# A change to a kernel

A Trainium2 kernel in raw Bass. Each change is traced through the code before it is run; then its result is given, and at the end why.

## The kernel

This version passes the check below. Parts that the changes do not touch are left out, as marked.

~~~python
from contextlib import ExitStack
import concourse.bass as bass
from concourse import mybir
F32 = mybir.dt.float32
I32 = mybir.dt.int32
BF16 = mybir.dt.bfloat16
U32 = mybir.dt.uint32
F32R = mybir.dt.float32r
ALU = mybir.AluOpType
ACT = mybir.ActivationFunctionType
AX = mybir.AxisListType
P = 128
BIG = 1.0e30
EPS = 1e-5
SLOPE = 0.2
def build(nc, x, src, dst, gW, att_src, att_dst, g_bias, gW_res, ln1_g, ln1_b, ln2_g, ln2_b,
          f_w1, f_b1, f_w2, f_b2, Wr, br, ln_g, ln_b, W1, b1, W2, b2, out):
    N, D = x.shape
    HEADS, HD = att_src.shape
    HID = f_w1.shape[1]
    E = Wr.shape[1]
    KC = D // P
    MC = HID // P
    NT = -(-N // P)
    NB = -(-NT // 4)
    EB = 256
    NEB = dst.shape[0] // EB
    WIN = NT + 1
    GS = 8
    NG = -(-(NEB + NT - 1) // GS)
    NSTEP = NG * GS
    NK = -(-NSTEP // P)
    GT = 2 * GS
    HC = HD + 1
    AGG = HEADS * HC
    ROW = AGG + HEADS
    WROW = ROW + HEADS
# ... lines 38 to 40 left out
    CAP = -(-N // SLOT) * SLOT + SLOT
    XROW = D + 1 + E
    NGB = 4
    ctx = ExitStack()
    with ctx:
        pe, dve, act, pool, sp = nc.tensor, nc.vector, nc.scalar, nc.gpsimd, nc.sync
        def sem(name):
            return ctx.enter_context(nc.semaphore(name))
        def dram(name, shape, dt=F32):
            return nc.dram_tensor(name, shape, dt, kind="Internal").ap()
# ... lines 51 to 59 left out
        def rows_of(b):
            return slice(4 * b * P, (4 * b + tiles_of(b)) * P)
        node_table = dram("node_table", [NT * P, ROW])
# ... lines 63 to 68 stand in the diff
        WSZ = KC * HID
        PIECE = 512
        NPIECE = 2 * WSZ // PIECE
        split_w = dram("split_w", [E, 2, 2, P, WSZ])
        bank = [ctx.enter_context(nc.psum_tensor(f"bank{i}", [P, 512], F32)) for i in range(8)]
        def keep(name, shape, dt=F32):
# ... lines 75 to 82 stand in the diff
                     for i in range(2)]
        filled = keep("filled", [P, E])
        wr_sb = keep("wr_sb", [P, KC, E])
# ... lines 86 to 92 left out
        win_mem = keep("win_mem", [P, WIN * WROW])
        win = cut(win_mem, 0, WIN, WROW)
# ... lines 95 to 111 stand in the diff
        o += 2 * KC * 512
        res_st = [part(o + i * 4 * D, 4, D) for i in range(2)]
# ... lines 114 to 118 left out
        att = part(o, 2, D)
        att_tmp = part(o + 2 * D, D)
# ... lines 121 to 130 stand in the diff
        first_w = part(PB0 + 400, NEB)
        iota_b = part(PB0 + 800, 400).bitcast(I32)
        le = part(PB0 + 1200, NEB)
        rows_i = part(PB0 + 1600, NK, EB).bitcast(I32)
# ... lines 135 to 162 stand in the diff
        piece_hi, piece_lo = ([sb1(f"piece_{n}{i}", [P, PIECE], F32R) for i in range(2)] for n in ("hi", "lo"))
        early.close()
        middle = ExitStack()
        def sb2(name, shape, dt=F32):
            return middle.enter_context(nc.sbuf_tensor(name, shape, dt))
# ... lines 168 to 201 left out
        def sb3(name, shape, dt=F32):
            return late.enter_context(nc.sbuf_tensor(name, shape, dt))
# ... lines 204 to 230 left out
        pool_const, dve_const, dve_step, act_step, pool_step = (
            sem(n) for n in ("pool_const", "dve_const", "dve_step", "act_step", "pool_step"))
        x_loaded = [sem(f"x_loaded{i}") for i in range(3)]
        win_set = sem("win_set")
# ... lines 235 to 237 left out
        h_made, h_kept, r_made, res_added = sem("h_made"), sem("h_kept"), sem("r_made"), sem("res_added")
# ... lines 239 to 242 left out
        rows_gathered, new_ready, last_ready = sem("rows_gathered"), sem("new_ready"), sem("last_ready")
        steps_stored = sem("steps_stored")
# ... lines 245 to 260 stand in the diff
        def nodes_sp():
# ... lines 262 to 298 left out
        def step(ins):
            ins.then_inc(dve_step, 1)
            dve_steps[0] += 1
            return dve_steps[0]
        def stats_of(srcs, which):
            stats, mv, _ = norm_bufs[which]
# ... lines 305 to 312 left out
        def normalize(j, to, xt, which):
            _, mv, rstd = norm_bufs[which]
            return dve.tensor_scalar(to, xt, mv[:, j, 0:1], rstd[:, j:j + 1], ALU.subtract, ALU.mult)
        def inverse_root(n, which):
            _, mv, rstd = norm_bufs[which]
            return pool.tensor_tensor(rstd[:, 0:n], mv[:, 0:n, 1], neg_half[:, 0:n], ALU.pow)
# ... lines 319 to 327 stand in the diff
                    t = step(dve.tensor_tensor(att_tmp, Wc[:, k, 0:D], att[:, s, :], ALU.mult))
# ... lines 329 to 379 left out
        def nodes_pool():
            pool.memset(ident[:, :], 0.0).then_inc(pool_const, 1)
            pool.memset(ones[:, :], 1.0).then_inc(pool_const, 1)
            pool.memset(neg_half[:, :], -0.5).then_inc(pool_const, 1)
            pool.wait_ge(pool_const, 1)
            pool.affine_select(out=ident[:, :], in_=ident[:, :], compare_op=ALU.not_equal,
# ... lines 386 to 391 stand in the diff
                    for s in range(2):
# ... lines 393 to 395 left out
        def nodes_pe():
            for i in range(NB + 2):
# ... lines 398 to 417 left out
                        ins.then_inc(r_made, 1)
# ... lines 419 to 425 stand in the diff
                        if i - 1 in COLS:
                            pe.wait_ge(cols_copied, 2 * NK * (COLS.index(i - 1) + 1) - 1 + k)
# ... lines 428 to 431 left out
        def nodes_act():
            for i in range(NB + 2):
# ... lines 434 to 443 left out
                if 1 <= i <= NB:
# ... lines 445 to 449 left out
                    for k in range(KC):
                        act.wait_ge(x_turned, KC * b + k + 1)
                        act.activation(xnT[b % 2][:, k, 0:n * P], bank[k][:, 0:n * P], ACT.Identity,
                                       scale=g1[:, 0, k:k + 1], bias=g1[:, 1, k:k + 1]).then_inc(xnT_ready, 1)
# ... lines 454 to 456 left out
        def prep_sp(i):
# ... lines 458 to 460 left out
            if i == 2:
                with nc.allow_non_contiguous_dma(reason="one element per step"):
                    sp.wait_ge(steps_located, 2)
# ... lines 464 to 470 stand in the diff
                sp.wait_ge(last_ready, 1)
                sp.dma_start(step_last.rearrange("(c p) e -> p c e", p=P), rows_n).then_inc(steps_stored, 16)
        def prep_pool(i):
            if i == 0:
                pool.iota(iota_b[0:1, 0:NEB], pattern=[[1, NEB]], base=0, channel_multiplier=0).then_inc(pool_const, 1)
                pool.iota(kcol[:, :], pattern=[[P, NK]], base=0, channel_multiplier=1).then_inc(pool_const, 1)
            if i == 4:
                pool.wait_ge(steps_located, 1)
                for c in range(NK):
                    at = bass.IndirectOffsetOnAxis(ap=tk_i[:, c:c + 1], axis=0)
                    pool.indirect_dma_start(rows_i[:, c, :], None, dst_rows, at).then_inc(rows_gathered, 16)
                    pool.indirect_dma_start(rows_s[:, c, :].bitcast(I32), None, src_rows, at).then_inc(rows_gathered, 16)
# ... lines 483 to 489 stand in the diff
                    pe.wait_ge(last_ready, 1)
                else:
                    pe.wait_ge(src_as_float, 1)
                for q in range(NK * 2):
# ... lines 494 to 498 left out
                    else:
                        pe.wait_ge(cols_copied, 2 * NK * COLS.index(i) + q - 1)
                    source = {6: src_f[:, c, j * P:(j + 1) * P], 7: rows_d[:, c, 1 + j * P:1 + (j + 1) * P],
                              9: rows_n[:, c, j * P:(j + 1) * P]}[i]
                    pe.transpose(bank[bk][:, 0:P], source, ident[:, :]).then_inc(cols_turned, 1)
# ... lines 504 to 510 stand in the diff
                dve.wait_ge(dve_step, t)
                t = step(dve.memset(first_w[0:1, 0:1], 0.0))
                dve.wait_ge(dve_step, t)
                dve.tensor_tensor(first_w[0:1, :], first_w[0:1, :], iota_b[0:1, 0:NEB], ALU.add).then_inc(firsts_ready, 1)
# ... lines 515 to 537 left out
            if i == 3:
                wr = win_row[:, :].rearrange("o (g k) -> o g k", k=GS)
                dve.wait_ge(prep_loaded, 32)
# ... lines 541 to 546 stand in the diff
                    t = step(dve.tensor_tensor(win_word[:, :], win_word[:, :], win_delta[:, :, k], ALU.bitwise_or))
                    dve.wait_ge(dve_step, t)
            if i == 5:
                dve.wait_ge(rows_gathered, 16 * 2 * NK)
                t = step(dve.memset(rows_d[:, :, :], -1.0e6))
                dve.wait_ge(dve_step, t)
                for c in range(NK):
# ... lines 554 to 559 stand in the diff
                dve.tensor_scalar(rows_n, rows_n, -BIG, None, ALU.mult).then_inc(new_ready, 1)
            if i in COLS:
                target = {6: src_col, 7: dst_col, 9: last_col}[i]
                for q in range(NK * 2):
                    c, j, bk = q // 2, q % 2, q % 2
# ... lines 565 to 583 stand in the diff
            return range(N_PIECES * g // (NG - 2), N_PIECES * (g + 1) // (NG - 2)) if 0 <= g < NG - 2 else range(0)
# ... lines 585 to 587 left out
        def load_piece(i):
            e, which, q = piece_at(i)
            columns = (HID, D)[which]
            whole, part = (1, columns // PIECE) if columns >= PIECE else (PIECE // columns, 1)
            at, width = q // part * whole, min(columns, PIECE)
            if i >= 2:
                sp.wait_ge(piece_low, i - 1)
            sp.dma_start(piece_full[i % 2][:, :].rearrange("p (k c) -> p k c", k=whole),
                         W_pieces[which][e][:, at:at + whole, q % part * width:(q % part + 1) * width]).then_inc(piece_loaded[i % 2], 16)
        def store_piece(i):
            e, which, q = piece_at(i)
            sp.wait_ge(piece_high, i + 1)
# ... lines 600 to 620 stand in the diff
            pool.wait_ge(residual_written[0], 16 * ((NB + 1) // 2))
            pool.wait_ge(residual_written[1], 16 * (NB // 2))
            pool.wait_ge(h_kept, NT)
# ... lines 624 to 631 left out
        def edges_sp():
# ... lines 633 to 635 left out
            with nc.allow_non_contiguous_dma(reason="small vectors, one element per partition"):
# ... lines 637 to 639 left out
                for e in range(E):
# ... lines 641 to 866 stand in the diff
                        dve.wait_ge(cand_turned, n)
# ... lines 868 to 897 stand in the diff
        x1_written = [sem(f"x1_written{i}") for i in range(2)]
# ... lines 899 to 1162 left out
            def v(ins):
                dve.wait_ge(dve_step, step(ins))
# ... lines 1165 to 1342 left out
        def experts_sp():
# ... lines 1344 to 1347 left out
            sp.dma_start(sums[NT * P:, :].rearrange("(p i) c -> p i c", i=2), filling[:, :, 0:D]).then_inc(filled_sp, 16)
            sp.dma_start(expert_rows[E * CAP:, :].rearrange("(p i) c -> p i c", i=2), filling).then_inc(filled_sp, 16)
# ... lines 1350 to 1356 stand in the diff
                row[j] = sp.value_load(slot_i[0:1, 1, j:j + 1], min_val=0, max_val=E * CAP)
# ... lines 1358 to 1397 left out
            def v(ins):
                dve.wait_ge(dve_step, step(ins))
# ... lines 1400 to 1610 left out
~~~

## The check

Each version is built for the chip and then run in the instruction-level simulator with its race detector on. The run must end, and the outputs must be finite and agree with the reference within bounds. A version can fail by a data race, a semaphore race, a deadlock, NaN or inf, wrong values, a read of memory that it has not written, or a refusal by the build. The simulator fills memory that was never written with NaN and refuses most reads of bytes that still belong to an earlier tile. The race detector takes semaphore waits and drains, with what follows from them, as order. Queue order serves between TensorE's matmuls and transposes, except in the row-tile case below; on another engine it does not order a compute instruction's write after an earlier compute instruction's read, whatever the distance. It also counts as data races, when nothing orders them, two engines on one PSUM bank and 32-partition quadrant, reads included; two matmuls from different row tiles of one tiling mode into one bank and quadrant; and two Pool instructions in which different Q7 cores both read or both write the same 16 partitions, the cores being counted from each operand's start partition. A wait on an engine's compute instruction covers its earlier compute instructions. Most reads of SBUF or PSUM bytes last written under another tensor's name are refused, padding included.

## Change 1, to the kernel above

~~~diff
--- before.py
+++ after.py
@@ -63,6 +63,8 @@
         residual = dram("residual", [NT * P, D])
         step_new = dram("step_new", [NK * P, EB])
         step_last = dram("step_last", [NK * P, EB])
+        step_dst = dram("step_dst", [NK * P, EB], BF16)
+        step_same = dram("step_same", [NG, HEADS, GS])
         sums = dram("sums", [NT * P + SLOT, D])
         expert_rows = dram("expert_rows", [E * CAP + SLOT, XROW])
         step_win = dram("step_win", [NK * P, 1], I32)
@@ -75,8 +77,6 @@
             return ctx.enter_context(nc.sbuf_tensor(name, shape, dt))
         ident = keep("ident", [P, P])
         iota_row = keep("iota_row", [P, P])
-        iota16 = keep("iota16", [P, P], BF16)
-        ident16 = keep("ident16", [P, P], BF16)
         ones = keep("ones", [P, P])
         neg_half = keep("neg_half", [P, 8])
         norm_bufs = [[keep(f"{name}{i}", shape) for name, shape in (("stats", [P, 4, 6]), ("mv", [P, 4, 2]), ("rstd", [P, 4]))]
@@ -95,17 +95,18 @@
         early = ExitStack()
         def sb1(name, shape, dt=F32):
             return early.enter_context(nc.sbuf_tensor(name, shape, dt))
+        NOH = 3
         OH0 = NGB * GT * ROW
-        OT0 = OH0 + 2 * GT * P
-        edge_mem = sb1("edge_mem", [P, OT0 + 2 * GT * P])
+        OT0 = OH0 + NOH * GT * P
+        DR0 = OT0 + 2 * GT * P
+        END = DR0 + GT * P
+        edge_mem = sb1("edge_mem", [P, END])
         def part(offset, *shape):
             return cut(edge_mem, offset, *shape)
-        def half_part(offset):
-            return part(offset, GT * P // 2).bitcast(BF16).rearrange("p (t n) -> p t n", n=P)
         gath = [part(i * GT * ROW, GT, ROW) for i in range(NGB)]
-        onehot = [part(OH0 + i * GT * P, GT, P) for i in range(2)]
-        onehot16 = [half_part(OT0 + i * GT * P // 2) for i in range(2)]
-        onehot_t = [half_part(OT0 + (2 + i) * GT * P // 2) for i in range(2)]
+        onehot = [part(OH0 + i * GT * P, GT, P) for i in range(NOH)]
+        onehot_t = [part(OT0 + i * GT * P, GT * P) for i in range(2)]
+        dst_row = [part(DR0 + i * GT * P // 2, GT * P // 2).bitcast(BF16) for i in range(2)]
         xs = [part(i * 4 * D, 4, D) for i in range(3)]
         o = 12 * D
         xnT = [part(o + i * KC * 512, KC, 512) for i in range(2)]
@@ -121,10 +122,10 @@
         bias_b = part(o + 3 * D, D)
         src_col = sb1("src_col", [P, NK * P, 2], I32)
         dst_col = sb1("dst_col", [P, NK * P, 2])
-        last_col = sb1("last_col", [P, NK * P, 2])
-        win_row = sb1("win_row", [1, NSTEP], I32)
-        win_delta = sb1("win_delta", [1, NG, GS], I32)
+        last_col = sb1("last_col", [P, NK * P, 2], BF16)
         win_word = sb1("win_word", [1, NG], I32)
+        node_id = sb1("node_id", [P, 1])
+        node_id_i = sb1("node_id_i", [P, 1], I32)
         g1 = sb1("g1", [P, 2, KC])
         PB0 = OH0
         first = part(PB0, NEB).bitcast(I32)
@@ -135,28 +136,30 @@
         rows_s = part(PB0 + 1600 + NK * EB, NK, EB)
         rows_d = part(PB0 + 1600 + 2 * NK * EB, NK, EB + 2)
         rows_n = part(PB0 + 1600 + 3 * NK * EB + 16, NK, EB)
-        assert PB0 + 1600 + 4 * NK * EB + 16 <= OT0 + 2 * GT * P
+        rows_16 = part(PB0 + 1600 + 4 * NK * EB + 16, NK * EB // 2).bitcast(BF16).rearrange("p (c e) -> p c e", e=EB)
+        o = PB0 + 1600 + 4 * NK * EB + 16 + NK * EB // 2
+        win_row, win_delta = part(o, NSTEP)[0:1, :].bitcast(I32), part(o + NSTEP, NG, GS)[0:1, :, :].bitcast(I32)
+        same_row = part(o + 2 * NSTEP, NG, GS)[0:1, :, :]
+        assert o + 3 * NSTEP <= END - P
         src_f = rows_i[:, :, :].bitcast(F32)
         count = sb1("count", [P, 4 * 5])
         kf, tf, wf = count[:, 0:NK], count[:, NK:2 * NK], count[:, 2 * NK:3 * NK]
         kcol = sb1("kcol", [P, NK], I32)
         tk_i = sb1("tk_i", [P, NK], I32)
         wk_i = sb1("wk_i", [P, NK], I32)
-        iota_i = part(OT0 + 2 * GT * P - P, P).bitcast(I32)
+        iota_i = part(END - P, P).bitcast(I32)
         seg_new = [sb1(f"seg_new{i}", [HEADS * GS, EB]) for i in range(2)]
         seg_last = [sb1(f"seg_last{i}", [HEADS * GS, EB]) for i in range(2)]
         seg_max = sb1("seg_max", [HEADS * GS, EB])
         asrc = sb1("asrc", [P, 2, GS, HEADS])
-        cand = sb1("cand", [P, 3, 2, GS, HEADS + 1], BF16)
-        cand_rest = sb1("cand_rest", [P, 2, GS, HEADS])
-        old = sb1("old", [P, GS, 2 * HEADS])
-        newm = sb1("newm", [P, GS, HEADS])
-        nodeval = sb1("nodeval", [P, GS, 2 * HEADS])
-        parts = sb1("parts", [P, 3, GS, 2 * HEADS], BF16)
-        rest = sb1("rest", [P, GS, 2 * HEADS])
-        shift0 = sb1("shift0", [P, GS, HEADS])
+        cand = sb1("cand", [P, 2, GS, HEADS + 1])
+        same = [sb1(f"same{i}", [P, HEADS * GS]) for i in range(2)]
         absent = sb1("absent", [P, GS])
-        scale = [sb1(f"scale{i}", [P, GS, HEADS]) for i in range(2)]
+        newm, topped, before, shift0 = (sb1(n, [P, HEADS * GS]) for n in ("newm", "topped", "before", "shift0"))
+        run = sb1("run", [P, 2, HEADS * GS + 1])
+        summit = sb1("summit", [P, 2, HEADS * GS])
+        nodeval = [sb1(f"nodeval{i}", [P, 2, HEADS, GS]) for i in range(2)]
+        scale = [sb1(f"scale{i}", [P, HEADS, GS]) for i in range(2)]
         score = sb1("score", [P, GT, HEADS])
         wgt = sb1("wgt", [P, GT, HEADS])
         piece_full = [sb1(f"piece_full{i}", [P, PIECE]) for i in range(2)]
@@ -245,16 +248,18 @@
         cols_turned, cols_copied, src_as_float = sem("cols_turned"), sem("cols_copied"), sem("src_as_float")
         gathered = [sem(f"gathered{i}") for i in range(NGB)]
         seg_loaded = [sem(f"seg_loaded{i}") for i in range(2)]
-        oh_ready, oh_turned, oht_ready, oh_wide = sem("oh_ready"), sem("oh_turned"), sem("oht_ready"), sem("oh_wide")
-        asrc_ready, asrc_turned = sem("asrc_ready"), sem("asrc_turned")
-        scanned, masked = sem("scanned"), sem("masked")
-        cand_turned, cand_high, cand_left, cand_middle, cand_split = (
-            sem(n) for n in ("cand_turned", "cand_high", "cand_left", "cand_middle", "cand_split"))
-        maxima_made, maxima_read = sem("maxima_made"), sem("maxima_read")
-        scale_taken, scale_ready, parts_ready = sem("scale_taken"), sem("scale_ready"), sem("parts_ready")
+        rows_spread = [sem(f"rows_spread{i}") for i in range(2)]
+        oh_ready, oht_ready, asrc_ready, asrc_turned = (
+            sem(n) for n in ("oh_ready", "oht_ready", "asrc_ready", "asrc_turned"))
+        scanned, masked, cand_turned, cand_ready = (sem(n) for n in ("scanned", "masked", "cand_turned", "cand_ready"))
+        maxima_made, maxima_read, maxima_kept, nodes_taken = (
+            sem(n) for n in ("maxima_made", "maxima_read", "maxima_kept", "nodes_taken"))
+        running_ready, nodeval_ready, scale_taken, scale_ready = (
+            sem(n) for n in ("running_ready", "nodeval_ready", "scale_taken", "scale_ready"))
         edge_vals, scored, weights_ready, weighted = sem("edge_vals"), sem("scored"), sem("weights_ready"), sem("weighted")
         summed, added = sem("summed"), sem("added")
-        edge_setup = sem("edge_setup")
+        edge_setup, same_ready, same_stored, dst_ready = (
+            sem(n) for n in ("edge_setup", "same_ready", "same_stored", "dst_ready"))
         piece_loaded, piece_stored = ([sem(f"{n}{i}") for i in range(2)] for n in ("piece_loaded", "piece_stored"))
         piece_high, piece_low = sem("piece_high"), sem("piece_low")
         n_const = 2 * KC + 5
@@ -319,9 +324,8 @@
         def nodes_dve():
             dve.wait_ge(pool_const, 5)
             dve.tensor_copy(iota_row[:, :], iota_i).then_inc(dve_const, 1)
-            dve.tensor_copy(iota16[:, :], iota_i).then_inc(dve_const, 1)
-            dve.wait_ge(pool_const, 7)
-            dve.tensor_copy(ident16[:, :], ident[:, :]).then_inc(dve_const, 1)
+            dve.wait_ge(pool_const, 8)
+            dve.tensor_copy(node_id[:, :], node_id_i[:, :]).then_inc(dve_const, 1)
             dve.wait_ge(const_loaded, 16 * n_const)
             for k in range(KC):
                 for s in range(2):
@@ -386,6 +390,7 @@
                                fill=1.0, base=0, pattern=[[-1, P]], channel_multiplier=1).then_inc(pool_const, 1)
             pool.iota(iota_i, pattern=[[1, P]], base=0, channel_multiplier=0).then_inc(pool_const, 1)
             pool.iota(fill_id[:, :], pattern=[[1, 2]], base=NT * P, channel_multiplier=2).then_inc(pool_const, 1)
+            pool.iota(node_id_i[:, :], pattern=[[0, 1]], base=0, channel_multiplier=1).then_inc(pool_const, 1)
             pool.iota(slot_number[:, :], pattern=[[1, NS]], base=0, channel_multiplier=0).then_inc(pool_const, 1)
             for i in range(NB + 2):
                 if 1 <= i <= NB:
@@ -419,7 +424,7 @@
                 if 1 <= i <= NB:
                     b = i - 1
                     pe.wait_ge(normed, b + 1)
-                    pe.wait_ge(pool_const, 7)
+                    pe.wait_ge(pool_const, 8)
                     for k in range(KC):
                         if b >= 1:
                             pe.wait_ge(xnT_ready, KC * (b - 1) + k + 1)
@@ -464,7 +469,14 @@
                     sp.dma_start(step_win.rearrange("(c p) o -> p (c o)", p=P), wk_i[:, :]).then_inc(win_stored, 16)
                     sp.wait_ge(win_stored, 16)
                     sp.dma_start(win_row[:, :], step_win[0:NSTEP, :].rearrange("k o -> o k")).then_inc(prep_loaded, 16)
+            if i == 3:
+                with nc.allow_non_contiguous_dma(reason="runs of eight flags, once for each head"):
+                    sp.wait_ge(same_ready, 1)
+                    for h in range(HEADS):
+                        sp.dma_start(step_same[:, h, :].unsqueeze(0), same_row).then_inc(same_stored, 16)
             if i == 5:
+                sp.wait_ge(dst_ready, 1)
+                sp.dma_start(step_dst.rearrange("(c p) e -> p c e", p=P), rows_16).then_inc(steps_stored, 16)
                 sp.wait_ge(new_ready, 1)
                 sp.dma_start(step_new.rearrange("(c p) e -> p c e", p=P), rows_n).then_inc(steps_stored, 16)
             if i == 8:
@@ -483,7 +495,7 @@
         def prep_pe(i):
             if i == 0:
                 pe.wait_ge(firsts_ready, 1)
-                pe.wait_ge(pool_const, 7)
+                pe.wait_ge(pool_const, 8)
                 pe.matmul(bank[7][:, 0:NEB], ones[0:1, :], first_w[0:1, :], start=True, stop=True).then_inc(firsts_spread, 1)
             if i in COLS:
                 if i == 9:
@@ -504,7 +516,7 @@
         def prep_dve(i):
             if i == 0:
                 dve.wait_ge(prep_loaded, 16)
-                dve.wait_ge(pool_const, 9)
+                dve.wait_ge(pool_const, 10)
                 t = step(dve.tensor_single_scalar(first[0:1, :], first[0:1, :], 7, ALU.arith_shift_right))
                 dve.wait_ge(dve_step, t)
                 t = step(dve.tensor_scalar(first_w[0:1, :], first[0:1, :], float(NT - 1), None, ALU.min))
@@ -541,6 +553,11 @@
                 t = step(dve.tensor_tensor(win_delta[:, :, 1:GS], wr[:, :, 1:GS], wr[:, :, 0:1].to_broadcast([1, NG, GS - 1]), ALU.subtract))
                 t = step(dve.tensor_copy(win_word[:, :], wr[:, :, 0]))
                 dve.wait_ge(dve_step, t)
+                t = step(dve.tensor_tensor(same_row[:, :, 1:GS], wr[:, :, 1:GS], wr[:, :, 0:GS - 1], ALU.not_equal))
+                dve.wait_ge(dve_step, t)
+                t = step(dve.memset(same_row[:, :, 0:1], 1.0))
+                dve.wait_ge(dve_step, t)
+                dve.tensor_scalar(same_row[:, :, :], same_row[:, :, :], -BIG, None, ALU.mult).then_inc(same_ready, 1)
                 for k in range(1, GS):
                     t = step(dve.tensor_single_scalar(win_delta[:, :, k], win_delta[:, :, k], 3 + 3 * k, ALU.logical_shift_left))
                     dve.wait_ge(dve_step, t)
@@ -554,6 +571,7 @@
                     t = step(dve.tensor_scalar(rows_d[:, c, 1:EB + 1], rows_i[:, c, :], kf[:, c:c + 1], None, ALU.subtract))
                 dve.wait_ge(dve_step, t)
                 dve.tensor_copy(src_f, rows_s.bitcast(I32)).then_inc(src_as_float, 1)
+                dve.tensor_copy(rows_16, rows_d[:, :, 1:EB + 1]).then_inc(dst_ready, 1)
                 for c in range(NK):
                     t = step(dve.tensor_tensor(rows_n[:, c, :], rows_d[:, c, 1:EB + 1], rows_d[:, c, 0:EB], ALU.not_equal))
                 dve.wait_ge(dve_step, t)
@@ -565,19 +583,15 @@
                     dve.wait_ge(cols_turned, 2 * NK * COLS.index(i) + q + 1)
                     dve.tensor_copy(target[:, c * P:(c + 1) * P, j], bank[bk][:, 0:P]).then_inc(cols_copied, 1)
             if i == 8:
-                dve.wait_ge(steps_stored, 16)
+                dve.wait_ge(steps_stored, 32)
                 for c in range(NK):
                     ins = dve.tensor_tensor(rows_n[:, c, :], rows_d[:, c, 1:EB + 1], rows_d[:, c, 2:EB + 2], ALU.not_equal)
                 ins.then_inc(last_ready, 1)
         b_asrc, b_cand, b_ms, b_edge = bank[0], bank[0], bank[1], bank[2]
+        SUM_BANK = (3, 4, 5, 6, 7)
         n_small = 1 + KC + 3 + 3 * E
         n_table = 16 * NB
         QUART = GT // 4
-        LATE = [(3 * QUART + k, 3 * QUART + k + 1) for k in range(QUART)]
-        PIECES_M = [(0, QUART), (QUART, 2 * QUART), (2 * QUART, 3 * QUART)] + LATE
-        NM = len(PIECES_M)
-        def piece_of(t):
-            return next(m for m, (a, z) in enumerate(PIECES_M) if a <= t < z)
         W_pieces = [w.rearrange("e (k p) c -> e p k c", p=P) for w in (W1, W2)]
         N_PIECES = E * NPIECE
         def pieces_of(g):
@@ -600,21 +614,21 @@
             sp.dma_start(split_w[e, which, 0, :, q * PIECE:(q + 1) * PIECE], piece_hi[i % 2][:, :].bitcast(F32)).then_inc(piece_stored[i % 2], 16)
             sp.wait_ge(piece_low, i + 1)
             sp.dma_start(split_w[e, which, 1, :, q * PIECE:(q + 1) * PIECE], piece_lo[i % 2][:, :].bitcast(F32)).then_inc(piece_stored[i % 2], 16)
-        def pieces_stored(eng, upto):
-            for i in range(2):
-                if (upto + 1 - i) // 2 > 0:
-                    eng.wait_ge(piece_stored[i], 32 * ((upto + 1 - i) // 2))
         def high_piece(i):
             act.wait_ge(piece_loaded[i % 2], 16 * (i // 2 + 1))
             if i >= 2:
                 act.wait_ge(piece_stored[i % 2], 32 * (i // 2))
-                act.wait_ge(piece_low, i - 1)
             act.copy(piece_hi[i % 2][:, :], piece_full[i % 2][:, :]).then_inc(piece_high, 1)
         def low_piece(i):
             dve.wait_ge(piece_high, i + 1)
-            if i >= 2:
-                dve.wait_ge(piece_stored[i % 2], 32 * (i // 2))
             low(dve, piece_lo[i % 2][:, :], piece_full[i % 2][:, :], piece_hi[i % 2][:, :]).then_inc(piece_low, 1)
+        def window(eng, words, g, k):
+            if g not in words:
+                words[g] = eng.value_load(win_word[0:1, g:g + 1], min_val=0, max_val=(1 << 27) - 1)
+            w = words[g] & 63
+            if k:
+                w = w + ((words[g] >> (3 + 3 * k)) & 7)
+            return nc.s_assert_within(w, 0, WIN - 1, skip_runtime_bounds_check_because="a step's window is at most WIN - 1")
         def edges_pool():
             pool.wait_ge(table_written, n_table)
             pool.wait_ge(cols_copied, 2 * NK * 3)
@@ -641,226 +655,201 @@
                     sp.dma_start(epar[:, e, 0:KC], ln_g[e, :].rearrange("(k p) -> p k", p=P)).then_inc(small_loaded, 16)
                     sp.dma_start(epar[:, e, KC:2 * KC], ln_b[e, :].rearrange("(k p) -> p k", p=P)).then_inc(small_loaded, 16)
                     sp.dma_start(epar[:, e, 2 * KC:], b1[e, :].rearrange("(m p) -> p m", p=P)).then_inc(small_loaded, 16)
-            sp.wait_ge(steps_stored, 32)
+            sp.wait_ge(steps_stored, 48)
+            sp.wait_ge(same_stored, 16 * HEADS)
             load_piece(0)
             load_piece(1)
             for g in range(NG):
-                for i in pieces_of(g - 1):
+                for i in pieces_of(g - 2):
                     store_piece(i)
                     if i + 2 < N_PIECES:
                         load_piece(i + 2)
                 if g >= 2:
                     sp.wait_ge(masked, g - 1)
+                    sp.wait_ge(nodeval_ready, g - 1)
+                    sp.wait_ge(oht_ready, g - 1)
                 r = slice(g * GS, (g + 1) * GS)
+                sp.dma_start(dst_row[g % 2], step_dst[r, :].rearrange("k e -> (k e)").unsqueeze(0).to_broadcast([P, GS * EB])).then_inc(rows_spread[g % 2], 16)
+                sp.dma_start(same[g % 2][:, :], step_same[g, :, :].rearrange("h k -> (h k)").unsqueeze(0).to_broadcast([P, HEADS * GS])).then_inc(rows_spread[g % 2], 16)
                 sp.dma_start(seg_new[g % 2][:, :], step_new[r, :].unsqueeze(1).to_broadcast([GS, HEADS, EB])).then_inc(seg_loaded[g % 2], 16)
                 sp.dma_start(seg_last[g % 2][:, :], step_last[r, :].unsqueeze(1).to_broadcast([GS, HEADS, EB])).then_inc(seg_loaded[g % 2], 16)
         def edges_act():
+            words, steps = {}, [0]
+            def step(ins):
+                ins.then_inc(act_step, 1)
+                steps[0] += 1
+                act.wait_ge(act_step, steps[0])
+            def one_hot(n):
+                if n >= NOH:
+                    act.wait_ge(summed, GS * (n - NOH) + GS)
+                for t in range(GT):
+                    k = n * GS + t // 2
+                    ins = act.activation(onehot[n % NOH][:, t, :], iota_row[:, :], ACT.Abs, scale=-1.0, bias=dst_col[:, k, t % 2:t % 2 + 1])
+                step(ins)
+                act.activation(onehot[n % NOH], onehot[n % NOH], ACT.Relu, scale=-1.0, bias=ones[:, 0:1]).then_inc(oh_ready, 1)
+            def one_hot_turned(n):
+                act.wait_ge(rows_spread[n % 2], 32 * (n // 2 + 1))
+                if n >= 2:
+                    act.wait_ge(edge_vals, n - 1)
+                step(act.activation(onehot_t[n % 2], dst_row[n % 2], ACT.Abs, scale=-1.0, bias=node_id[:, :]))
+                act.activation(onehot_t[n % 2], onehot_t[n % 2], ACT.Relu, scale=-1.0, bias=ones[:, 0:1]).then_inc(oht_ready, 1)
+            def keep_maxima(g):
+                act.wait_ge(running_ready, g + 1)
+                for k in range(GS):
+                    ins = act.copy(win[:, window(act, words, g, k), AGG:ROW], run[:, 0, 1:].rearrange("p (h k) -> p h k", k=GS)[:, :, k])
+                ins.then_inc(maxima_kept, 1)
+                act.wait_ge(maxima_kept, g + 1)
+            def take_nodes(n):
+                if n >= 2:
+                    act.wait_ge(edge_vals, n - 1)
+                    act.wait_ge(scale_taken, n - 1)
+                for k in range(GS):
+                    ins = act.copy(nodeval[n % 2][:, :, :, k], win[:, window(act, words, n, k), AGG:WROW].rearrange("p (s h) -> p s h", s=2))
+                ins.then_inc(nodes_taken, 1)
             act.wait_ge(cols_copied, 2 * NK * 3)
-            act.wait_ge(new_ready, 1)
-            act.wait_ge(steps_stored, 32)
+            act.wait_ge(h_kept, NT)
+            act.wait_ge(win_set, 3)
+            act.wait_ge(dve_const, 2)
+            act.wait_ge(steps_stored, 48)
             for g in range(-1, NG + 1):
                 n = g + 1
                 if n < NG:
-                    o16 = onehot16[n % 2]
-                    if n >= 2:
-                        act.wait_ge(maxima_made, n - 1)
-                        act.wait_ge(oh_wide, n - 1)
-                    for t in range(GT):
-                        k = n * GS + t // 2
-                        ins = act.activation(o16[:, t, :], iota16[:, :], ACT.Abs, scale=-1.0, bias=dst_col[:, k, t % 2:t % 2 + 1])
-                    ins.then_inc(act_step, 1)
-                    act.wait_ge(act_step, n + 1)
-                    act.activation(o16, o16, ACT.Relu, scale=-1.0, bias=ones[:, 0:1]).then_inc(oh_ready, 1)
-                    if n >= 2:
-                        act.wait_ge(edge_vals, n - 1)
-                    for q in range(2):
-                        act.wait_ge(oh_turned, 2 * n + q + 1)
-                        act.copy(onehot_t[n % 2][:, q * GT // 2:(q + 1) * GT // 2, :],
-                                 bank[3 + q][:, :].bitcast(BF16).rearrange("p (t n) -> p t n", n=P)).then_inc(oht_ready, 1)
-                    for i in pieces_of(n):
-                        high_piece(i)
                     gb = gath[n % NGB].rearrange("p (k j) c -> p k j c", j=2)
                     act.wait_ge(gathered[n % NGB], 16 * GT * (n // NGB + 1))
                     if n >= 1:
                         act.wait_ge(asrc_turned, n)
                     act.copy(asrc[:, :, :, :], gb[:, :, :, AGG:ROW].rearrange("p k j h -> p j k h")).then_inc(asrc_ready, 1)
+                    one_hot(n)
+                    if n >= 1:
+                        act.wait_ge(maxima_made, n)
+                    act.copy(cand[:, :, :, HEADS:HEADS + 1], last_col[:, n * GS:(n + 1) * GS, :].rearrange("p k j -> p j k").unsqueeze(3))
+                    act.wait_ge(cand_turned, n + 1)
+                    act.copy(cand[:, :, :, 0:HEADS], b_cand[:, EB:EB + P].rearrange("p (j k h) -> p j k h", j=2, k=GS)).then_inc(cand_ready, 1)
+                if 0 <= g < NG:
+                    act.wait_ge(scored, g + 1)
+                    if g >= 1:
+                        act.wait_ge(weighted, 4 * g)
+                    act.activation(wgt[:, :, :], score[:, :, :], ACT.Exp).then_inc(weights_ready, 1)
+                    keep_maxima(g)
+                if n < NG:
+                    take_nodes(n)
                 if 0 <= g < NG:
                     act.wait_ge(scale_taken, g + 1)
                     act.activation(scale[g % 2][:, :, :], scale[g % 2][:, :, :], ACT.Exp).then_inc(scale_ready, 1)
                 if n < NG:
-                    values = b_cand[:, EB:EB + P].rearrange("p (j k h) -> p j k h", j=2, k=GS)
-                    if n >= 1:
-                        act.wait_ge(maxima_made, n)
-                    act.copy(cand[:, 0, :, :, HEADS:HEADS + 1],
-                             last_col[:, n * GS:(n + 1) * GS, :].rearrange("p k j -> p j k").unsqueeze(3))
-                    act.wait_ge(cand_turned, n + 1)
-                    act.copy(cand[:, 0, :, :, 0:HEADS], values).then_inc(cand_high, 1)
-                if 0 <= g < NG:
-                    act.wait_ge(scored, g + 1)
-                    if g >= 1:
-                        act.wait_ge(weighted, NM * g)
-                    act.activation(wgt[:, :, :], score[:, :, :], ACT.Exp).then_inc(weights_ready, 1)
-                if n < NG:
-                    act.wait_ge(cand_left, n + 1)
-                    act.copy(cand[:, 1, :, :, 0:HEADS], cand_rest[:, :, :, :]).then_inc(cand_middle, 1)
-                if 0 <= g < NG:
-                    act.wait_ge(oh_ready, g + 1)
-                    if g >= 2:
-                        act.wait_ge(summed, GS * (g - 2) + GS)
-                    act.copy(onehot[g % 2], onehot16[g % 2]).then_inc(oh_wide, 1)
+                    for i in pieces_of(n):
+                        high_piece(i)
+                    one_hot_turned(n)
         def edges_pe():
             pe.wait_ge(edge_setup, 1)
             pe.wait_ge(cols_copied, 2 * NK * 3)
             pe.wait_ge(res_added, NT)
             pe.wait_ge(h_kept, NT)
             pe.wait_ge(xnT_ready, KC * NB)
-            pe.wait_ge(dve_const, 3)
             for g in range(-1, NG + 1):
                 n = g + 1
-                if g >= 1:
-                    for k in range(GS):
-                        sum_step(g - 1, k)
                 if n < NG:
-                    o16 = onehot16[n % 2]
-                    pe.wait_ge(oh_ready, n + 1)
-                    for q in range(2):
-                        if n >= 1:
-                            pe.wait_ge(oht_ready, 2 * (n - 1) + q + 1)
-                        turned = bank[3 + q][:, :].bitcast(BF16)
-                        for j in range(GT // 2):
-                            ins = pe.transpose(turned[:, j * P:(j + 1) * P], o16[:, q * GT // 2 + j, :], ident16[:, :])
-                        ins.then_inc(oh_turned, 1)
                     pe.wait_ge(asrc_ready, n + 1)
                     if n >= 1:
-                        pe.wait_ge(cand_left, n)
+                        pe.wait_ge(scanned, n)
+                        pe.wait_ge(cand_ready, n)
                     for j in range(2):
                         ins = pe.transpose(b_asrc[0:HEADS * GS, j * P:(j + 1) * P], asrc[:, j, :, :].rearrange("p k h -> p (k h)"), ident[:, :])
                     ins.then_inc(asrc_turned, 1)
+                if g >= 1:
+                    for k in range(GS // 2):
+                        sum_step(g - 1, k)
                 if 0 <= g < NG:
-                    pe.wait_ge(parts_ready, g + 1)
-                    pe.wait_ge(oht_ready, 2 * g + 2)
+                    pe.wait_ge(nodeval_ready, g + 1)
+                    pe.wait_ge(oht_ready, g + 1)
                     if g >= 1:
                         pe.wait_ge(scored, g)
                     for t in range(GT):
-                        for i in range(3):
-                            ins = pe.matmul(b_edge[:, t * 16:(t + 1) * 16], onehot_t[g % 2][:, t, :], parts[:, i, t // 2, :],
-                                            start=(i == 0), stop=(i == 2))
+                        ins = pe.matmul(b_edge[:, t * 16:(t + 1) * 16], onehot_t[g % 2][:, t * P:(t + 1) * P],
+                                        nodeval[g % 2][:, :, :, t // 2], start=True, stop=True)
                     ins.then_inc(edge_vals, 1)
                 if n < NG:
                     pe.wait_ge(masked, n + 1)
                     for j in range(2):
                         ins = pe.transpose(b_cand[:, EB + j * 64:EB + (j + 1) * 64], seg_max[:, j * P:(j + 1) * P], ident[0:64, 0:64])
                     ins.then_inc(cand_turned, 1)
-                    pe.wait_ge(cand_split, n + 1)
+                if g >= 1:
+                    for k in range(GS // 2, GS):
+                        sum_step(g - 1, k)
+                if n < NG:
+                    pe.wait_ge(oh_ready, n + 1)
+                    pe.wait_ge(cand_ready, n + 1)
                     if n >= 1:
                         pe.wait_ge(maxima_read, n)
                     for k in range(GS):
                         for j in range(2):
-                            for i in range(3):
-                                ins = pe.matmul(b_ms[:, k * 9:(k + 1) * 9], o16[:, 2 * k + j, :], cand[:, i, j, k, :],
-                                                start=(i == j == 0), stop=(j == 1 and i == 2))
+                            ins = pe.matmul(b_ms[:, k * 9:(k + 1) * 9], onehot[n % NOH][:, 2 * k + j, :], cand[:, j, k, :],
+                                            start=(j == 0), stop=(j == 1))
                     ins.then_inc(maxima_made, 1)
         def sum_step(g, k):
             at = g * GS + k
-            pe.wait_ge(weighted, NM * g + piece_of(2 * k + 1) + 1)
-            pe.wait_ge(oh_wide, g + 1)
-            if at >= 3:
-                pe.wait_ge(added, at - 2)
+            pe.wait_ge(weighted, 4 * g + (2 * k + 1) // QUART + 1)
+            pe.wait_ge(oh_ready, g + 1)
+            if at >= len(SUM_BANK):
+                pe.wait_ge(added, at - len(SUM_BANK) + 1)
             for j in range(2):
-                ins = pe.matmul(bank[5 + at % 3][:, 0:AGG], onehot[g % 2][:, 2 * k + j, :], gath[g % NGB][:, 2 * k + j, 0:AGG],
-                                start=(j == 0), stop=(j == 1))
+                ins = pe.matmul(bank[SUM_BANK[at % len(SUM_BANK)]][:, 0:AGG], onehot[g % NOH][:, 2 * k + j, :],
+                                gath[g % NGB][:, 2 * k + j, 0:AGG], start=(j == 0), stop=(j == 1))
             ins.then_inc(summed, 1)
         def edges_dve():
             words = {}
-            def window(g, k):
-                if g not in words:
-                    words[g] = dve.value_load(win_word[0:1, g:g + 1], min_val=0, max_val=(1 << 27) - 1)
-                w = words[g] & 63
-                if k:
-                    w = w + ((words[g] >> (3 + 3 * k)) & 7)
-                return nc.s_assert_within(w, 0, WIN - 1, skip_runtime_bounds_check_because="a step's window is at most WIN - 1")
+            def v(ins):
+                dve.wait_ge(dve_step, step(ins))
             def node_chain(g):
-                ms = b_ms[:, 0:9 * GS].rearrange("p (k c) -> p k c", c=9)
-                window(g, 0)
+                ms = b_ms[:, 0:9 * GS].rearrange("p (k c) -> p c k", c=9)
+                nv = nodeval[g % 2]
+                nv_max, nv_dst = (nv[:, s, :, :].rearrange("p h k -> p (h k)") for s in range(2))
                 dve.wait_ge(maxima_made, g + 1)
-                t = step(dve.tensor_scalar(absent[:, :], ms[:, :, HEADS], BIG, -BIG, ALU.mult, ALU.add))
-                dve.wait_ge(dve_step, t)
-                dve.tensor_tensor(newm[:, :, :], ms[:, :, 0:HEADS], absent[:, :].unsqueeze(2).to_broadcast([P, GS, HEADS]), ALU.add).then_inc(maxima_read, 1)
+                v(dve.tensor_scalar(absent[:, :], ms[:, HEADS, :], BIG, -BIG, ALU.mult, ALU.add))
+                dve.tensor_tensor(newm[:, :].rearrange("p (h k) -> p h k", k=GS), ms[:, 0:HEADS, :],
+                                  absent[:, :].unsqueeze(1).to_broadcast([P, HEADS, GS]), ALU.add).then_inc(maxima_read, 1)
                 dve.wait_ge(maxima_read, g + 1)
-                for k in range(GS):
-                    w = window(g, k)
-                    if k:
-                        dve.wait_ge(dve_step, t)
-                    t = step(dve.tensor_copy(old[:, k, :], win[:, w, AGG:WROW]))
-                    yield
-                    dve.wait_ge(dve_step, t)
-                    t = step(dve.tensor_tensor(win[:, w, AGG:ROW], win[:, w, AGG:ROW], newm[:, k, :], ALU.max))
-                    yield
-                dve.wait_ge(dve_step, t)
+                dve.wait_ge(nodes_taken, g + 1)
+                v(dve.tensor_tensor(topped[:, :], newm[:, :], nv_max, ALU.max))
+                dve.wait_ge(rows_spread[g % 2], 32 * (g // 2 + 1))
                 if g >= 1:
-                    dve.wait_ge(edge_vals, g)
-                step(dve.tensor_tensor(newm[:, :, :], newm[:, :, :], old[:, :, 0:HEADS], ALU.max))
-                t = step(dve.tensor_copy(nodeval[:, :, 0:HEADS], old[:, :, HEADS:2 * HEADS]))
-                yield
-                dve.wait_ge(dve_step, t)
-                for m in (newm[:, :, :], old[:, :, 0:HEADS]):
-                    t = step(dve.tensor_tensor(m, m, nodeval[:, :, 0:HEADS], ALU.add))
-                yield
-                dve.wait_ge(dve_step, t)
-                step(dve.scalar_tensor_tensor(nodeval[:, :, HEADS:2 * HEADS], newm[:, :, :], SLOPE, newm[:, :, :], ALU.mult, ALU.max))
-                t = step(dve.scalar_tensor_tensor(shift0[:, :, :], old[:, :, 0:HEADS], SLOPE, old[:, :, 0:HEADS], ALU.mult, ALU.max))
-                yield
-                dve.wait_ge(dve_step, t)
-                t = step(dve.tensor_copy(parts[:, 0, :, :], nodeval[:, :, :]))
+                    dve.wait_ge(maxima_kept, g)
+                dve.tensor_tensor_scan(run[:, 0, 1:], same[g % 2][:, :], topped[:, :], -BIG, ALU.add, ALU.max).then_inc(running_ready, 1)
+                dve.wait_ge(running_ready, g + 1)
+                v(dve.tensor_tensor(before[:, :], run[:, 0, 0:HEADS * GS], same[g % 2][:, :], ALU.add))
+                v(dve.tensor_tensor(run[:, 1, 1:], before[:, :], nv_max, ALU.max))
+                v(dve.tensor_tensor(summit[:, :, :], run[:, :, 1:], nv_dst.unsqueeze(1).to_broadcast([P, 2, HEADS * GS]), ALU.add))
+                dve.scalar_tensor_tensor(nv_max, summit[:, 0, :], SLOPE, summit[:, 0, :], ALU.mult, ALU.max).then_inc(nodeval_ready, 1)
+                v(dve.scalar_tensor_tensor(shift0[:, :], summit[:, 1, :], SLOPE, summit[:, 1, :], ALU.mult, ALU.max))
+                dve.wait_ge(nodeval_ready, g + 1)
                 if g >= 2:
                     dve.wait_ge(added, GS * (g - 2) + GS)
-                dve.tensor_tensor(scale[g % 2][:, :, :], shift0[:, :, :], nodeval[:, :, HEADS:2 * HEADS], ALU.subtract).then_inc(scale_taken, 1)
-                yield
-                dve.wait_ge(dve_step, t)
-                t = step(dve.tensor_tensor(rest[:, :, :], nodeval[:, :, :], parts[:, 0, :, :], ALU.subtract))
-                yield
-                dve.wait_ge(dve_step, t)
-                t = step(dve.tensor_copy(parts[:, 1, :, :], rest[:, :, :]))
-                yield
-                dve.wait_ge(dve_step, t)
-                dve.tensor_tensor(parts[:, 2, :, :], rest[:, :, :], parts[:, 1, :, :], ALU.subtract).then_inc(parts_ready, 1)
+                dve.tensor_tensor(scale[g % 2][:, :, :].rearrange("p h k -> p (h k)"), shift0[:, :], nv_max, ALU.subtract).then_inc(scale_taken, 1)
+            def scale_and_add(p, k):
+                at = p * GS + k
+                acc = win[:, window(dve, words, p, k), 0:AGG]
+                acc_h = acc.rearrange("p (h c) -> p h c", c=HC)
+                dve.wait_ge(scale_ready, p + 1)
+                if at:
+                    dve.wait_ge(added, at)
+                v(dve.tensor_tensor(acc_h, acc_h, scale[p % 2][:, :, k].unsqueeze(2).to_broadcast([P, HEADS, HC]), ALU.mult))
+                dve.wait_ge(summed, at + 1)
+                dve.tensor_tensor(acc, acc, bank[SUM_BANK[at % len(SUM_BANK)]][:, 0:AGG], ALU.add).then_inc(added, 1)
             def messages(g, m):
-                first_, end = PIECES_M[m]
-                r = slice(first_, end)
+                r = slice(m * QUART, (m + 1) * QUART)
                 rows_ = gath[g % NGB][:, r, 0:AGG].rearrange("p t (h c) -> p t h c", c=HC)
                 dve.wait_ge(weights_ready, g + 1)
-                dve.tensor_tensor(rows_, rows_, wgt[:, r, :].unsqueeze(3).to_broadcast([P, end - first_, HEADS, HC]), ALU.mult).then_inc(weighted, 1)
-            dve.memset(cand[:, 1:3, :, :, HEADS:HEADS + 1], 0.0).then_inc(edge_setup, 1)
+                dve.tensor_tensor(rows_, rows_, wgt[:, r, :].unsqueeze(3).to_broadcast([P, QUART, HEADS, HC]), ALU.mult).then_inc(weighted, 1)
+            dve.memset(run[:, 0, 0:1], -BIG).then_inc(edge_setup, 1)
             dve.wait_ge(table_written, n_table)
-            dve.wait_ge(steps_stored, 32)
+            dve.wait_ge(steps_stored, 48)
+            dve.wait_ge(edge_setup, 1)
             dve.wait_ge(dve_step, dve_steps[0])
             for g in range(-1, NG + 1):
                 n = g + 1
-                if g >= 0:
-                    small = node_chain(g) if g < NG else iter(())
-                    next(small, None)
-                    for k in range(GS if g >= 1 else 0):
-                        p, at = g - 1, (g - 1) * GS + k
-                        if k < QUART:
-                            messages(p, 3 + k)
-                            next(small, None)
-                        w = window(p, k)
-                        acc = win[:, w, 0:AGG]
-                        acc_h = acc.rearrange("p (h c) -> p h c", c=HC)
-                        dve.wait_ge(scale_ready, p + 1)
-                        if at:
-                            dve.wait_ge(added, at)
-                        t_scaled = step(dve.tensor_tensor(acc_h, acc_h, scale[p % 2][:, k, :].unsqueeze(2).to_broadcast([P, HEADS, HC]), ALU.mult))
-                        next(small, None)
-                        dve.wait_ge(dve_step, t_scaled)
-                        dve.wait_ge(summed, at + 1)
-                        dve.tensor_tensor(acc, acc, bank[5 + at % 3][:, 0:AGG], ALU.add).then_inc(added, 1)
-                        next(small, None)
-                    for _ in small:
-                        pass
+                if 0 <= g < NG:
+                    node_chain(g)
                 if n < NG:
-                    for i in pieces_of(n):
-                        low_piece(i)
                     dve.wait_ge(asrc_turned, n + 1)
                     dve.wait_ge(seg_loaded[n % 2], 32 * (n // 2 + 1))
                     if n >= 1:
@@ -868,30 +857,28 @@
                     dve.tensor_tensor_scan(seg_max[:, :], seg_new[n % 2][:, :], b_asrc[0:HEADS * GS, 0:EB], -BIG, ALU.add, ALU.max).then_inc(scanned, 1)
                     dve.wait_ge(scanned, n + 1)
                     dve.tensor_tensor(seg_max[:, :], seg_max[:, :], seg_last[n % 2][:, :], ALU.mult).then_inc(masked, 1)
+                if g >= 1:
+                    for k in range(GS // 2):
+                        scale_and_add(g - 1, k)
+                if n < NG:
+                    for i in pieces_of(n - 1):
+                        low_piece(i)
                 if 0 <= g < NG:
-                    gb = gath[g % NGB]
                     ev = b_edge[:, 0:16 * GT].rearrange("p (t c) -> p t c", c=16)
                     dve.wait_ge(edge_vals, g + 1)
                     dve.wait_ge(gathered[g % NGB], 16 * GT * (g // NGB + 1))
                     if g >= 1:
                         dve.wait_ge(weights_ready, g)
-                    t = step(dve.tensor_tensor(score[:, :, :], gb[:, :, AGG:ROW], ev[:, :, 0:HEADS], ALU.add))
-                    dve.wait_ge(dve_step, t)
-                    t = step(dve.scalar_tensor_tensor(score[:, :, :], score[:, :, :], SLOPE, score[:, :, :], ALU.mult, ALU.max))
-                    dve.wait_ge(dve_step, t)
-                    dve.tensor_tensor(score[:, :, :], score[:, :, :], ev[:, :, HEADS:16], ALU.subtract).then_inc(scored, 1)
-                if n < NG:
-                    values = b_cand[:, EB:EB + P].rearrange("p (j k h) -> p j k h", j=2, k=GS)
-                    dve.wait_ge(cand_high, n + 1)
-                    dve.tensor_tensor(cand_rest[:, :, :, :], values, cand[:, 0, :, :, 0:HEADS], ALU.subtract).then_inc(cand_left, 1)
+                    v(dve.tensor_tensor(score[:, :, :], gath[g % NGB][:, :, AGG:ROW], ev[:, :, HEADS:16], ALU.add))
+                    v(dve.scalar_tensor_tensor(score[:, :, :], score[:, :, :], SLOPE, score[:, :, :], ALU.mult, ALU.max))
+                    v(dve.tensor_tensor(score[:, :, :], score[:, :, :], ev[:, :, 0:HEADS], ALU.subtract))
+                    dve.tensor_scalar(score[:, :, :], score[:, :, :], 0.0, None, ALU.min).then_inc(scored, 1)
+                if g >= 1:
+                    for k in range(GS // 2, GS):
+                        scale_and_add(g - 1, k)
                 if 0 <= g < NG:
-                    messages(g, 0)
-                if n < NG:
-                    dve.wait_ge(cand_middle, n + 1)
-                    dve.tensor_tensor(cand[:, 2, :, :, 0:HEADS], cand_rest[:, :, :, :], cand[:, 1, :, :, 0:HEADS], ALU.subtract).then_inc(cand_split, 1)
-                if 0 <= g < NG:
-                    messages(g, 1)
-                    messages(g, 2)
+                    for m in range(4):
+                        messages(g, m)
         layer_weights, layer_vectors = sem("layer_weights"), sem("layer_vectors")
         fw_high, fw_low, layer_pool, layer_dve = sem("fw_high"), sem("fw_low"), sem("layer_pool"), sem("layer_dve")
         layer_in = [sem(f"layer_in{i}") for i in range(2)]
@@ -1350,7 +1337,8 @@
             for e in range(1, E, 2):
                 at = sp.value_load(fill_at[0:1, e:e + 1], min_val=0, max_val=E * CAP)
                 sp.dma_start(expert_rows[bass.ds(at, SLOT), :].rearrange("(p i) c -> p i c", i=2), filling).then_inc(filled_sp, 16)
-            pieces_stored(sp, N_PIECES)
+            for i in range(2):
+                sp.wait_ge(piece_stored[i], 32 * ((N_PIECES + 1 - i) // 2))
             expert, row, changed = {}, {}, {}
             def pick(j):
                 expert[j] = sp.value_load(slot_i[0:1, 0, j:j + 1], min_val=0, max_val=E - 1)
~~~

### Trace

1. Hunks in order.
- DRAM: `step_dst` (bf16), `step_same` added; in SBUF `iota16`, `ident16` removed.
- `edge_mem`: three fp32 `onehot`, two fp32 `onehot_t`, two bf16 `dst_row`; `last_col` becomes bf16; `win_row`, `win_delta`, `same_row`, `rows_16` move into `edge_mem`; `node_id`; new small buffers; new semaphores.
- One more Pool iota; `pool_const` waits 7→8, 9→10; `dve_const` now reaches 2.
- Prep: `same_row` and `rows_16` made and stored; `steps_stored` 16→32, 32→48.
- `high_piece`/`low_piece` lose waits; pieces lag differently.
- `edges_sp`, `edges_act`, `edges_pe`, `sum_step`, `edges_dve` rewritten; sums use banks 3–7.
- `experts_sp`: `pieces_stored` inlined.

2. Space. `HEADS*GS` = 64 (from `ident[0:64, 0:64]`), so HEADS = 8, GT = 16. Old: `onehot` 4096 words plus 4096 after OT0 = 8192. New: 6144 + 4096 + 2048 = 12288 words, +16 KiB per partition. `last_col` saves NK·512 bytes, and `win_row`, `win_delta`, `iota16`, `ident16`, `parts`, `rest` go. D, N and `win_mem` are not printed as numbers, so the total cannot be formed.

3. `pool_const`. Printed increments: three memsets, `affine_select` (4), `iota_i` (5), `fill_id` (6), `node_id_i` (7), `slot_number` (8), then two in `prep_pool(0)` (10). The waits at 8 and 10 match. ScalarE's `dve_const >= 2` covers `iota_row` and `node_id`.

4. `steps_stored`. `step_dst` and `step_new` each add 16; VectorE waits 32 before rewriting `rows_n`; `step_last` is issued only after `last_ready`, which follows that wait. So 32 and 48 each have one meaning. `same_stored` waits the full 16·8 = 128.

5. Prep aliases. Do ScalarE's first `onehot[0]` writes race with prep buffers at PB0 = OH0? ScalarE waits `steps_stored >= 48`, which follows `last_ready` on VectorE (covering `same_row`, `win_delta`, `rows_16` work). The `step_same` DMAs read `same_row` at about PB0 + 1600 + 4.5·NK·256; for NK ≥ 3 that is near 5100 words, in `onehot[2]`. `one_hot(2)` follows `one_hot_turned(0)`, which waits `rows_spread[0]`, issued by SP after `same_stored`. The `dst_row` DMAs overwrite `iota_i`; its reader at `dve_const` 1 is covered by the later VectorE `last_ready`. All are one tensor name, `edge_mem`.

6. `rows_spread`, `seg_loaded`. SP at g=2 waits `masked`, `nodeval_ready`, `oht_ready` ≥ 1. `oht_ready` 1 follows the Abs read of `dst_row[0]`; `nodeval_ready` 1 follows the scan and `before` reads of `same[0]`. VectorE's wait `rows_spread[0] >= 32` in `node_chain(0)` precedes `nodeval_ready` 1, so the next DMAs are not yet issued.

7. Pieces. ScalarE does `high_piece` of `pieces_of(n)` in its trip g = n−1. VectorE does `low_piece` of `pieces_of(n-1)` in trip g = n−1, so group m in trip m. SP stores group m in trip m+2 before that trip's DMAs, and loads i+2 right after store i. If a group holds three or more pieces: ScalarE in trip −1 needs piece 2, loaded only at SP trip 2 after `store_piece(0)`, which needs `piece_low` 1 from VectorE trip 0; that trip starts with `node_chain(0)`, needing `maxima_made` 1 and `nodes_taken` 1, both reachable before `high_piece`. It then scans n=1, needing `asrc_turned` 2, needing `asrc_ready` 2 from ScalarE trip 0. ScalarE would be stuck in trip −1: a deadlock. With at most two per group: group 1 (pieces 2, 3) in ScalarE trip 0 needs SP trip 2's stores, needing VectorE trip 0's lows, needing `asrc_ready` 2 and `piece_high` 2, both earlier. That closes. Group m in ScalarE trip m−1 needs SP trip m+1, whose previous trip waited `oht_ready >= m-1`, given in ScalarE trip m−3. For single-piece groups piece i−2 lies earlier still. N_PIECES/(NG−2) is not given; the outcome turns on it being at most 2. The last group NG−3 is stored at SP trip NG−1. `piece_stored` wait in `high_piece` implies `piece_low`, since the second store waited on it; `low_piece` inherits it through `piece_high`.

8. Ring order within a trip. ScalarE trip g: `cand_turned` g+2 needs PE trip g past `edge_vals` and sums k<4 of g−1. These need `weighted` of g−1 (VectorE trip g−1, needing `weights_ready` g, ScalarE trip g−1) and `added >= at-4`, at most 8(g−1)−1, from trip g−1. `nodeval_ready` g+1 needs `nodes_taken` g+1 and `maxima_kept` g, both ScalarE trip g−1. PE's second half k=4..7 needs `added` up to 8(g−1)+3, VectorE's first half. `one_hot(n)` waits `summed >= 8(n-2)`, made in PE trip g−1. `scale_ready` g comes at the end of ScalarE trip g−1. No cycle.

9. Bank 0. PE's asrc transposes (partitions 0–63) wait `scanned` n and `cand_ready` n. The cand transposes wait `masked` n+1, after the scan. ScalarE reads after `cand_turned`. Closed. Bank 1: `maxima_read` n covers both VectorE reads. Bank 2: `scored` g covers the `ev` reads; single matmuls with `start=True` clear bits, not data, per the Trainium skill's PSUM page. In bank 1 each k group of two finishes before the next starts.

10. `win[:, w, AGG:ROW]`. `keep_maxima(g)` writes eight copies with register windows, without waits between them; consecutive steps may share a window, so these are write-after-write on one engine, and the copy of k must land after k−1. They also follow the reads of `take_nodes(g)` in trip g−1. Is that write-after-read ordered? `running_ready` g+1 comes after VectorE's wait `nodes_taken >= g+1`. Closed. `take_nodes` follows `act.wait_ge(maxima_kept, g + 1)`.

11. The repeated write. When `win_delta` for k equals that for k−1, two ScalarE copies write identical bytes with no semaphore between. `same_row` exists because such repeats occur: steps number NEB+NT−1 over NT windows. In the old code each k was separated by `dve.wait_ge(dve_step, t)`. The check states that queue order serves only on TensorE; ScalarE's queue is FIFO in issue, but nothing here waits for completion. The check's text names write-after-read explicitly and leaves write-after-write unnamed, yet only waits and drains count as order.

12. Other same-engine neighbours. `cand` is rewritten after `maxima_made` n. `scale[g%2]` Exp follows `scale_taken`. `score` rewrite waits `weights_ready` g; `wgt` waits `weighted` 4g. `run[:, 0, 1:]` rewrite waits `maxima_kept` g; earlier VectorE reads are covered by `v` waits. `nv_max` write follows `v` waits covering its reads, and PE's read of trip g−2 through `take_nodes`' `edge_vals` wait. `shift0` rewrite versus the `scale_taken` read is covered by intervening `scanned` or `v` waits. `same_row` ops each wait. `seg_max` keeps `cand_turned` n.

13. Values. The scan runs over (h k) with −BIG at k=0 and on window change; `before` takes the shifted `run`; the new `min(…, 0)` bounds Exp. bf16 `dst_row` is exact below 256 and rounds away from 0..127 above. The `nodeval` order (max, dst) matches `ev`.

14. Weighing. Counts and banks close. Two dangers remain: the unordered repeated writes in `keep_maxima`, certain to occur in group 0 if the detector counts them, and the deadlock of step 7, which needs three pieces per group and depends on unprinted sizes. A stuck trip −1 would come before `keep_maxima(0)`, but the two-buffer design suggests at most two pieces. The forecast is a data race on `win[:, w, AGG:ROW]`.

Verdict before the run: it fails with a data race (chance of passing: 38 in 100).

### Result

The version failed with a data race.

~~~text
RaceCondition: Single-core race (core 0)
WRITE(win_mem) without proper synchronization with prior op WRITE(win_mem) which is Activation instruction #177, but this WRITE is only synchronized with Activation instructions through #172.
Prior Instruction I-9761 : ACT TensorCopy wait:S[running_ready]>=1 out=[dt.float32@win_mem_set:R[Activation_tmp_9620][[14000, 128], [1, 8]]] in=[dt.float32@run_set+1:[[130, 128], [8, 8]]] 
Current Instruction I-9762 : ACT TensorCopy out=[dt.float32@win_mem_set:R[Activation_tmp_9635][[14000, 128], [1, 8]]] in=[dt.float32@run_set+2:[[130, 128], [8, 8]]] 
Prior Instruction Traceback:
  File 
~~~

## Trying a fix

Step 11 found this: I-9761 and I-9762 are the copies for k=0 and k=1 in `keep_maxima(0)`. Instruction #177 is the k=0 copy; Activation order reached only #172. Each copy but the last needs a counted wait, so that a repeated window keeps the later step's maximum.

~~~diff
--- before.py
+++ after.py
@@ -698,4 +698,6 @@
                 for k in range(GS):
                     ins = act.copy(win[:, window(act, words, g, k), AGG:ROW], run[:, 0, 1:].rearrange("p (h k) -> p h k", k=GS)[:, :, k])
+                    if k < GS - 1:
+                        step(ins)
                 ins.then_inc(maxima_kept, 1)
                 act.wait_ge(maxima_kept, g + 1)
~~~

The first seven copies now count on `act_step` and are awaited; the eighth keeps `maxima_kept`. Every repeated window is then written in step order. The new waits depend only on ScalarE, so they add no cycle, and no space is used. `act_step` ends higher, which matters only if a left-out line counts on it. The run had passed trip −1, so its pieces did not deadlock. A later fault may still be hidden; a pass is likelier than not. Chance of passing: 72 in 100.

The patched version passed the check.

The pass confirms that waits between the copies were what the run lacked; the patched version was not run on a chip. The patch cures the fault and keeps the change. It makes neighbouring copies wait also where their windows differ, since the window is known only at run time. `maxima_kept` still orders the eighth copy before the next group. No left-out line proved to clash with the higher `act_step`.

## Why change 1 failed

By the check, only semaphore waits and drains, with what follows from them, count as order outside TensorE, so two ScalarE writes to the same bytes need a wait or a drain between them. Before the change VectorE updated these bytes, with `dve.wait_ge(dve_step, t)` between steps. The Trainium skill's page "PSUM — Partial Sum Buffer" calls ScalarE's queue strict FIFO; whether a chip would be harmed is unclear, as it was not run.

The trace in hindsight. Step 11 decided it. Its doubt, that the check's text "leaves write-after-write unnamed", is settled by the message, which reports a WRITE after a WRITE.

Step 1 lists `same_row` and `rows_16` among what moves into `edge_mem`; both are new. Step 5 misplaced `same_row`: it left out the `2 * NSTEP` offset. For NK = 3 the row starts at PB0 + 5600 or later, not near 5100, and for NK = 4 it lies past `onehot[2]`, in `onehot_t`. The order still holds, since `one_hot_turned` waits `rows_spread` before it writes there.

Step 7's deadlock rested on the unprinted N_PIECES/(NG−2). The patched version adds lines in `keep_maxima` alone and keeps the piece code, and its run ended, so these sizes cause no such deadlock. Step 2's open question of space is settled: the build accepted the kernel. Step 14 expected the race in group 0, and it came there.

To carry over. When a loop of writes on an engine other than TensorE takes its destination from a register and two trips can yield the same address, check that a semaphore wait, a drain or what follows from them orders each write before the next; a wait on the last instruction's increment orders only what comes after that wait.
